# A change to a kernel

A Trainium2 kernel in raw Bass. Each change is traced through the code before it is run; then its result is given, and at the end why.

## The inputs

From the reference program:

~~~python
kernel_name = 'mk_vit_tower_d2_tok_img4096_r4_0674cf'
~~~

The reference program's inputs, by name, type and shape:

~~~text
x: float32 [16, 128, 64, 2]
L0_tok_log_dt: float32 [128]
L0_tok_B: float32 [128, 64, 2]
L0_tok_inv_A_real: float32 [128, 64]
L0_tok_A_imag: float32 [128, 64]
L0_attn_Wq: float32 [1024, 1024]
L0_attn_Wk: float32 [1024, 256]
L0_attn_Wv: float32 [1024, 256]
L0_attn_Wo: float32 [1024, 1024]
L0_ffn_route_w: float32 [8, 1024]
L0_ffn_A: float32 [8, 16, 1024]
L0_ffn_Bw: float32 [8, 1024, 16]
L1_ffn_W_base: float32 [1024, 1024]
L1_ffn_b_base: float32 [1024]
L1_ffn_enc0: float32 [32, 1024]
L1_ffn_enc1: float32 [8, 1024]
L1_ffn_coefs0: float32 [3, 1024, 32]
L1_ffn_coefs1: float32 [3, 1024, 8]
L1_ffn_mask0: bool [3, 1024, 32]
L1_ffn_mask1: bool [3, 1024, 8]
~~~

## The kernel

This version passes the check below. Parts that the changes do not touch are left out, as marked.

~~~python
import math
from contextlib import ExitStack
import numpy as np
import concourse.bass as bass
from concourse import mybir
DEBUG = None
FLAG_FROM = 0.0
F32 = mybir.dt.float32
BF16 = mybir.dt.bfloat16
F32R = mybir.dt.float32r
U32 = mybir.dt.uint32
U8 = mybir.dt.uint8
# ... lines 13 to 19 left out
HEADS, KV, DH = 32, 8, 32
# ... lines 21 to 28 left out
LB = 128
LA = L // LB
HC = 8
NCH = T // HC
def s4d_phase(nc, d, cst, s4d_out, qbuf, wload):
    ctx = ExitStack()
    with ctx:
# ... lines 36 to 54 left out
        rnd = sb("rnd", [P, HC * LB])
# ... lines 56 to 68 left out
        s_dec = sem("s_dec"); s_qd = sem("s_qd"); s_g1 = sem("s_g1"); s_g2 = sem("s_g2"); s_g = sem("s_g"); s_mm = sem("s_mm")
        s_st = sem("s_st")
        NB_TR = 1 + C // 4 + C // 4 + LA // 4 + LA // 4
        with nc.Block() as block:
            @block.sync
            def _(sp):
# ... lines 75 to 82 left out
                def store(i):
                    for par in range(2):
                        sp.wait_ge(s_st, 4 * i + 2 * par + 2)
                        dst = s4d_out[:, :, bass.ds((i * 2 + par) * HC, HC), :].rearrange("c a t b -> (c a) (t b)")
                        sp.dma_start(dst, ST[:, par, :]).then_inc(d_st[par], 16)
# ... lines 88 to 97 left out
            def _(dve):
# ... lines 99 to 109 left out
                dve.wait_ge(s_exp1, 1)
                link(V.tensor_scalar(dtAr[:, :], Ar[:, :], dt[:, 0:1], -1.0, ALU.mult, ALU.mult))
                V.tensor_tensor(dec[:, :, :], dtAr[:, :].unsqueeze(1).to_broadcast([P, LA, N]),
                                avec[:, :].unsqueeze(2).to_broadcast([P, LA, N]), ALU.mult).then_inc(s_rate, 1)
                link(V.tensor_scalar(th[:, :], Aim[:, :], dt[:, 0:1], None, ALU.mult))
                link(V.tensor_scalar(th[:, :], th[:, :], 1.0 / (2 * math.pi), None, ALU.mult))
                link(V.tensor_scalar(u[:, :], th[:, :], ROUND, ROUND, ALU.add, ALU.subtract))
                link(V.tensor_tensor(th[:, :], th[:, :], u[:, :], ALU.subtract))
                link(V.tensor_scalar(t128[:, :], th[:, :], float(LB), None, ALU.mult))
                link(V.tensor_scalar(u[:, :], t128[:, :], ROUND, ROUND, ALU.add, ALU.subtract))
                link(V.tensor_tensor(t128[:, :], t128[:, :], u[:, :], ALU.subtract))
                link(V.tensor_scalar(u[:, :], t128[:, :], 1.0 / LB, None, ALU.mult))
                link(V.tensor_tensor(ang[:, 1, :, :], u[:, :].unsqueeze(1).to_broadcast([P, LA, N]),
                                     avec[:, :].unsqueeze(2).to_broadcast([P, LA, N]), ALU.mult))
                link(V.tensor_scalar(ang[:, 0, :, :], ang[:, 1, :, :], 0.25, None, ALU.add))
                link(V.tensor_scalar(tmp[:, :, :, :], ang[:, :, :, :], ROUND, ROUND, ALU.add, ALU.subtract))
                V.tensor_tensor(ang[:, :, :, :], ang[:, :, :, :], tmp[:, :, :, :], ALU.subtract).then_inc(s_ang, 1)
                dve.wait_ge(s_exp2, 1)
                dve.wait_ge(s_sin, 1)
                link(V.tensor_tensor(zi[:, :], e1[:, :], sn[:, :], ALU.mult))
                link(V.tensor_scalar(e1[:, :], e1[:, :], 1.0, None, ALU.add))
                link(V.tensor_tensor(u[:, :], tnh[:, :], e1[:, :], ALU.mult))
                link(V.tensor_tensor(v[:, :], sh[:, :], sh[:, :], ALU.mult))
                link(V.tensor_scalar(v[:, :], v[:, :], -2.0, None, ALU.mult))
                link(V.tensor_tensor(zr[:, :], u[:, :], v[:, :], ALU.mult))
                link(V.tensor_tensor(zr[:, :], zr[:, :], u[:, :], ALU.add))
                link(V.tensor_tensor(zr[:, :], zr[:, :], v[:, :], ALU.add))
                link(V.tensor_scalar(Ar[:, :], Ar[:, :], -1.0, None, ALU.mult))
                link(V.tensor_tensor(u[:, :], Ar[:, :], Ar[:, :], ALU.mult))
                link(V.tensor_tensor(v[:, :], Aim[:, :], Aim[:, :], ALU.mult))
                link(V.tensor_tensor(den[:, :], u[:, :], v[:, :], ALU.add))
                link(V.reciprocal(den[:, :], den[:, :]))
                for out, a, b, op in ((qr, zr, zi, ALU.add), (qi, zi, zr, ALU.subtract)):
                    link(V.tensor_tensor(u[:, :], a[:, :], Ar[:, :], ALU.mult))
                    link(V.tensor_tensor(v[:, :], b[:, :], Aim[:, :], ALU.mult))
                    link(V.tensor_tensor(u[:, :], u[:, :], v[:, :], op))
                    link(V.tensor_tensor(out[:, :], u[:, :], den[:, :], ALU.mult))
                for out, a, b, op in ((wr, qr, qi, ALU.subtract), (wi, qi, qr, ALU.add)):
                    link(V.tensor_tensor(u[:, :], a[:, :], Bt[:, :, 0], ALU.mult))
                    link(V.tensor_tensor(v[:, :], b[:, :], Bt[:, :, 1], ALU.mult))
                    link(V.tensor_tensor(u[:, :], u[:, :], v[:, :], op))
                    link(V.tensor_scalar(out[:, :], u[:, :], 2.0, None, ALU.mult))
                link(V.tensor_tensor(ang[:, :, :, :], ang[:, :, :, :],
                                     dec[:, :, :].unsqueeze(1).to_broadcast([P, 2, LA, N]), ALU.mult))
                WR = wr[:, :].unsqueeze(1).to_broadcast([P, LA, N])
                WI = wi[:, :].unsqueeze(1).to_broadcast([P, LA, N])
                link(V.tensor_tensor(tmp[:, 0, :, :], ang[:, 0, :, :], WR, ALU.mult))
                link(V.tensor_tensor(tmp[:, 1, :, :], ang[:, 1, :, :], WI, ALU.mult))
                link(V.tensor_tensor(W1[:, :, :, 0], tmp[:, 0, :, :], tmp[:, 1, :, :], ALU.subtract))
                link(V.tensor_tensor(tmp[:, 0, :, :], ang[:, 1, :, :], WR, ALU.mult))
                link(V.tensor_tensor(tmp[:, 1, :, :], ang[:, 0, :, :], WI, ALU.mult))
                link(V.tensor_tensor(tmp[:, 0, :, :], tmp[:, 0, :, :], tmp[:, 1, :, :], ALU.add))
                link(V.tensor_scalar(W1[:, :, :, 1], W1[:, :, :, 0], -1.0, None, ALU.mult))
                for r in range(2):
                    link(V.tensor_scalar(W2[:, :, :, r], tmp[:, 0, :, :], -1.0, None, ALU.mult))
                    link(V.tensor_copy(Td[:, 0, :, r], th[:, :]))
                    link(V.tensor_copy(Td[:, 1, :, r], dtAr[:, :]))
                V.tensor_copy(u[:, 0:1], wr[:, 0:1]).then_inc(s_w, 1)
                dve.wait_ge(s_ev, NB_TR)
                def turns(i):
                    for k in range(HC):
                        last = V.tensor_scalar(Q[:, bass.ds(q_at(i) + k, 1), :], iota_b[:, :], TT[:, 0, bass.ds(i * HC + k, 1)],
                                               quarter[:, 0:1], ALU.mult, ALU.add)
                    last.then_inc(s_a1, 1)
                    dve.wait_ge(s_a1, 3 * i + 1)
                    chunk = Q[:, bass.ds(q_at(i), HC), :].rearrange("p t b -> p (t b)")
                    V.tensor_scalar(rnd[:, :], chunk, ROUND, ROUND, ALU.add, ALU.subtract).then_inc(s_a1, 1)
                    dve.wait_ge(s_a1, 3 * i + 2)
                    V.tensor_tensor(chunk, chunk, rnd[:, :], ALU.subtract).then_inc(s_a1, 1)
                    dve.wait_ge(s_a1, 3 * i + 3)
                    V.tensor_copy(rnd[:, 0:1], rnd[:, 1:2]).then_inc(s_turn, 1)
                with dve.Fori(0, NCH) as i:
                    turns(i)
                dve.wait_ge(s_qs, NCH)
                def mix(i):
                    for par in range(2):
                        k = i * 2 + par
                        if not (isinstance(i, int) and i == 0):
                            dve.wait_ge(s_mm, 4 * i + 2 * par - 2)
                        hs = bass.ds(k * HC, HC)
# ... lines 190 to 195 stand in the diff
                        V.tensor_tensor(G[:, par, :, :, :], G[:, par, :, :, :], G2[:, par, :, :, :], ALU.add).then_inc(s_g, 1)
                mix(0)
                with dve.Fori(1, NCH // 2) as i:
                    mix(i)
            @block.gpsimd
            def _(pool):
                pool.wait_ge(s_ev, NB_TR)
                def mix(i):
                    for par in range(2):
                        k = i * 2 + par
                        if not (isinstance(i, int) and i == 0):
                            pool.wait_ge(s_g, 2 * i + par - 1)
                        hs = bass.ds(k * HC, HC)
                        nc.gpsimd.tensor_tensor(G2[:, par, :, :, :], xsT[:, hs, :].unsqueeze(3).to_broadcast([P, HC, C, LA]),
                                                W2T[:, hs, :].unsqueeze(2).to_broadcast([P, HC, C, LA]), ALU.mult).then_inc(s_g2, 1)
                mix(0)
                with pool.Fori(1, NCH // 2) as i:
                    mix(i)
            @block.tensor
            def _(pe):
                pe.wait_ge(d_cst, 16 * len(cst))
                pe.wait_ge(s_xs, 1)
                bank = [0]
                def tr(srcs):
                    b = bank[0] % 8
                    if bank[0] >= 8:
                        pe.wait_ge(s_ev, bank[0] - 7)
                    for k, src in enumerate(srcs):
                        last = nc.tensor.transpose(ps[:, b, k * P:(k + 1) * P], src, ident[:, :])
                    last.then_inc(s_tr, 1)
                    bank[0] += 1
                for src in (X, XS):
                    for c in range(0, C, 4):
                        tr([src[:, c + k, :, :].rearrange("p n r -> p (n r)") for k in range(4)])
                pe.wait_ge(s_w, 1)
                tr([Td[:, k, :, :].rearrange("p n r -> p (n r)") for k in range(2)])
                for src in (W1, W2):
                    for a in range(0, LA, 4):
                        tr([src[:, a + k, :, :].rearrange("p n r -> p (n r)") for k in range(4)])
                def mm(i):
                    for par in range(2):
                        pe.wait_ge(s_qd, 2 * i + par + 1)
                        pe.wait_ge(s_g, 2 * i + par + 1)
                        for q in range(HC // 4):
                            if not (isinstance(i, int) and i == 0):
                                pe.wait_ge(s_st, 4 * i + 2 * par + q - 3)
                            for k in range(4):
                                h = q * 4 + k
                                last = nc.tensor.matmul(ps[:, par * 2 + q, k * P:(k + 1) * P],
                                                        G[:, par, h, :, :].rearrange("p c a -> p (c a)"),
                                                        Qd[:, par, h, :], start=True, stop=True)
                            last.then_inc(s_mm, 1)
                pe.wait_ge(s_ev, NB_TR)
                mm(0)
                with pe.Fori(1, NCH // 2) as i:
                    mm(i)
            @block.scalar
            def _(act):
                A = nc.scalar.activation
                act.wait_ge(d_par, 64)
                A(dt[:, :], logdt[:, :], ACT.Exp)
                A(Ar[:, :], invA[:, :], ACT.Exp).then_inc(s_exp1, 1)
                act.wait_ge(s_rate, 1)
                A(e1[:, :], dtAr[:, :], ACT.Exp)
                A(tnh[:, :], dtAr[:, :], ACT.Tanh, scale=0.5)
                A(dec[:, :, :], dec[:, :, :], ACT.Exp).then_inc(s_exp2, 1)
                act.wait_ge(s_ang, 1)
                A(sn[:, :], th[:, :], ACT.Sin, scale=TWO_PI)
                A(sh[:, :], th[:, :], ACT.Sin, scale=TWO_PI / 2)
                A(ang[:, :, :, :], ang[:, :, :, :], ACT.Sin, scale=TWO_PI).then_inc(s_sin, 1)
                bank = [0]
                def ev(dst, nb):
                    act.wait_ge(s_tr, bank[0] + 1)
                    A(dst, ps[:, bank[0] % 8, 0:nb * P].rearrange("p (k t) -> p k t", t=P), ACT.Copy).then_inc(s_ev, 1)
                    bank[0] += 1
                for dst in (xT, xsT):
                    for c in range(0, C, 4):
                        ev(dst[:, :, c:c + 4].rearrange("p t c -> p c t"), 4)
                ev(TT[:, :, :], 2)
                for dst in (W1T, W2T):
# ... lines 276 to 281 left out
                def decays(i):
                    for par in range(2):
                        k = i * 2 + par
                        if not (isinstance(i, int) and i == 0):
                            act.wait_ge(s_qd, 2 * i + par - 1)
                        for j in range(HC):
                            last = A(Ed[:, par, j, :], iota_b[:, :], ACT.Exp, scale=TT[:, 1, bass.ds(k * HC + j, 1)])
                        last.then_inc(s_dec, 1)
                def stage(i):
                    for par in range(2):
                        if not (isinstance(i, int) and i == 0):
                            act.wait_ge(d_st[par], 16 * i)
                        for q in range(HC // 4):
                            act.wait_ge(s_mm, 4 * i + 2 * par + q + 1)
                            A(ST[:, par, q * 512:(q + 1) * 512], ps[:, par * 2 + q, :], ACT.Copy).then_inc(s_st, 1)
# ... lines 297 to 307 left out
def attention_phase(nc, d, cst, s4d_out, HO, wraw, d_w):
    ctx = ExitStack()
    with ctx:
# ... lines 311 to 314 left out
        NG = HEADS // 4
# ... lines 316 to 340 left out
        with nc.Block() as block:
# ... lines 342 to 364 left out
            def _(pool):
# ... lines 366 to 369 left out
                    G.tensor_tensor(ve[:, :], mv[:, 1:2], eps[:, :], ALU.add).then_inc(s_rs, 1)
                    pool.wait_ge(s_rs, i * 2 + 1)
                    G.tensor_tensor(rs[:, :], ve[:, :], nhalf[:, :], ALU.pow).then_inc(s_rs, 1)
                def rope(i, m):
                    pool.wait_ge(s_rp, i * 3 + m + 1)
                    if m == 0:
                        wait(pool, s_tr, i, 3, 0)
                    w = slice(0, KVD) if m == 0 else slice(KVD + (m - 1) * 512, KVD + m * 512)
                    out = qk[:, w]
                    a, b = (x[:, m % 2, 0:512 if m else KVD] for x in (rp1, rp2))
                    if m:
                        out = out.rearrange("p (gi jj e) -> p jj gi e", gi=4, e=DH)
                        a, b = (x.rearrange("p (jj gi e) -> p jj gi e", gi=4, e=DH) for x in (a, b))
                    G.tensor_tensor(out, a, b, ALU.add).then_inc(s_qk, 1)
                def body(i, ahead):
                    rope(i, 0)
                    if ahead:
                        norm(i + 1)
                    rope(i, 1)
                    rope(i, 2)
                norm(0)
                low_parts(pool, G, 1)
                body(0, True)
                with pool.Fori(1, C - 1) as i:
                    body(i, True)
                body(C - 1, False)
            @block.vector
            def _(dve):
                V = nc.vector
                dve.wait_ge(d_c, 64)
                def stats(i):
                    dve.wait_ge(d_h, (i + 1) * 16)
                    V.bn_stats(st[:, 0, :], h3[:, bass.ds(i, 1), 0:512])
                    V.bn_stats(st[:, 1, :], h3[:, bass.ds(i, 1), 512:1024]).then_inc(s_ln, 1)
                    dve.wait_ge(s_ln, i + 1)
                    V.tensor_copy(nop[:, 0:1], eps[:, :])
                    V.bn_aggr(mv[:, :], st[:, :, :]).then_inc(s_mv, 1)
                def normalise(i):
                    dve.wait_ge(s_rs, i * 2 + 2)
                    wait(dve, s_tx, i, 2, 0)
                    V.tensor_scalar(xn[:, :], h3[:, bass.ds(i, 1), :], mv[:, 0:1], rs[:, 0:1], ALU.subtract, ALU.mult).then_inc(s_xn, 1)
                def rope(i, m):
                    dve.wait_ge(s_qkv, i * 3 + m + 1)
                    wait(dve, s_qk, i, 3, m - 1)
                    w = 512 if m else KVD
                    src = ps[:, B_Q + m % 2, 0:w].rearrange("p (h e) -> p h e", e=DH)
                    hd = w // DH
                    a, b = (x[:, m % 2, 0:w].rearrange("p (h e) -> p h e", e=DH) for x in (rp1, rp2))
                    if m == 0:
                        V.tensor_copy(vnew[:, :], ps[:, B_Q, w:2 * w]).then_inc(s_vn, 1)
                    V.tensor_tensor(a, src,
                                    cosr[:, :].unsqueeze(1).to_broadcast([P, hd, DH]), ALU.mult)
                    for half in range(2):
                        other = slice((1 - half) * 16, (1 - half) * 16 + 16)
                        own = slice(half * 16, half * 16 + 16)
                        last = V.tensor_tensor(b[:, :, own], src[:, :, other],
                                               sinr[:, own].unsqueeze(1).to_broadcast([P, hd, 16]), ALU.mult)
                    last.then_inc(s_rp, 1)
                def low_x(i):
                    wait(dve, s_qkv, i, 3, 0)
                    for half in range(2):
                        dve.wait_ge(s_txe, i * 2 + half + 1)
                        w = slice(4 * half, 4 * half + 4)
                        V.tensor_tensor(xlo[:, w, :].rearrange("p k t -> p (k t)"), ps[:, B_R + half, :],
                                        xhi[:, w, :].rearrange("p k t -> p (k t)").bitcast(F32), ALU.subtract).then_inc(s_xlo, 1)
                def values(i):
                    dve.wait_ge(s_vn, i + 1)
                    wait(dve, s_pv, i, NG, 0)
                    V.tensor_copy(Vt[:, :], vnew[:, :]).then_inc(s_v, 1)
                def maxima(i, g):
                    dve.wait_ge(s_sc, i * NG + g + 1)
                    V.tensor_reduce(mx[:, g % 2, :], ps[:, B_S + g % 2, :].rearrange("p (h k) -> p h k", k=T), AX.X, ALU.max).then_inc(s_mx, 1)
                    dve.wait_ge(s_mx, i * NG + g + 1)
                    V.tensor_scalar(mx[:, g % 2, :], mx[:, g % 2, :], -SCALE, None, ALU.mult).then_inc(s_nmx, 1)
                def probabilities(i, g):
                    dve.wait_ge(s_exp, i * NG + g + 1)
                    V.reciprocal(rsum[:, g % 2, :], rsum[:, g % 2, :]).then_inc(s_rc, 1)
                    dve.wait_ge(s_rc, i * NG + g + 1)
                    for j in range(4):
                        last = V.tensor_scalar(pr[:, g % 2, j, :], pr[:, g % 2, j, :], rsum[:, g % 2, j:j + 1], None, ALU.mult)
# ... lines 450 to 462 stand in the diff
                        if ahead and s == 5:
                            normalise(i + 1)
                        if first and s == 6:
                            rope(i, 1)
                    if ahead:
                        low_x(i + 1)
                    if first:
                        values(i)
                stats(0)
                normalise(0)
                low_parts(dve, V, 0)
                low_x(0)
                body(0, True, False, True)
                body(1, True, True, True)
                with dve.Fori(2, C - 1) as i:
                    body(i, True, True, True)
                body(C - 1, True, True, False)
                body(C, False, True, False)
            @block.tensor
            def _(pe):
                M = nc.tensor.matmul
                def transpose_x(i, peeled):
                    pe.wait_ge(s_xn, i + 1)
                    for half in range(2):
                        if not peeled:
                            pe.wait_ge(s_rev, i * 6 - 2 + half)
                        for k in range(4):
                            last = nc.tensor.transpose(ps[:, B_R + half, k * P:(k + 1) * P], xn[:, (4 * half + k) * P:(4 * half + k + 1) * P], ident[:, :])
                        last.then_inc(s_tx, 1)
                def transpose_qk(i, m, ahead):
                    pe.wait_ge(s_qk, i * 3 + m + 1)
                    if m == 0:
                        wait(pe, s_rev, i, 6, 0)
                    elif m == 1:
                        pe.wait_ge(s_xlo, i * 2 + 2)
                    elif ahead:
                        pe.wait_ge(s_xlo, i * 2 + 3)
                    else:
                        pe.wait_ge(s_rev, i * 6 + 4)
                    blocks = range(2) if m == 0 else range(4 * m - 2, 4 * m + 2)
                    for q, blk in enumerate(blocks):
                        last = nc.tensor.transpose(ps[:, B_R + m % 2, q * P:(q + 1) * P], qk[:, blk * P:(blk + 1) * P], ident[:, :])
                    last.then_inc(s_tr, 1)
                def project(i, steps, split):
                    for step in steps:
                        m, k = divmod(step, KC)
                        if k == 0:
                            if m == 0:
                                wait(pe, s_rp, i, 3, 0)
                                pe.wait_ge(s_xlo, i * 2 + 2)
                            if m == 1:
                                wait(pe, s_rp, i, 3, -1)
                            if m == 2:
                                pe.wait_ge(s_rp, i * 3 + 1)
                        if split and k % 4 == 0:
                            pe.wait_ge(s_wlo[k // 4], m + 1)
                        out, n = ps[:, B_Q + m % 2, :], slice(m * 512, m * 512 + 512)
                        M(out, xhi[:, k, :], whi[:, k, n], start=(k == 0), stop=False)
                        M(out, xhi[:, k, :], wlo[:, k, n], start=False, stop=False)
                        last = M(out, xlo[:, k, :], whi[:, k, n], start=False, stop=(k == KC - 1))
                        if k == KC - 1:
                            last.then_inc(s_qkv, 1)
                def scores(i, g):
                    if g == 0:
                        pe.wait_ge(s_rev, i * 6 + 6)
                    wait(pe, s_exp, i, NG, g - 1)
                    out = ps[:, B_S + g % 2, :]
                    M(out, identb[:, :], mask[:, :], start=True, stop=False)
                    M(out, qT[:, g // 4, g % 4, :], kT[:, g // 4, :, :].rearrange("p j t -> p (j t)"), start=False, stop=True).then_inc(s_sc, 1)
                def probsT(i, g):
                    pe.wait_ge(s_pn, i * NG + g + 1)
                    wait(pe, s_pte, i, NG, g)
                    for j in range(4):
                        last = nc.tensor.transpose(ps[:, B_PT, j * T:(j + 1) * T], pr[:, g % 2, j, :], ident[:, :])
                    last.then_inc(s_pt, 1)
                def values(i, g):
                    pe.wait_ge(s_pte, i * NG + g + 1)
                    wait(pe, s_pve, i, NG, g)
# ... lines 541 to 547 stand in the diff
                            probsT(i - 1, s - 2)
                        if second and s < NG and s > 0:
                            scores(i - 1, s)
                        if first:
# ... lines 552 to 563 stand in the diff
                        transpose_qk(i, 2, ahead)
                pe.wait_ge(d_c, 64)
                transpose_x(0, True)
                body(0, True, False, True)
                body(1, True, True, True)
                with pe.Fori(2, C - 1) as i:
                    body(i, True, True, True)
                body(C - 1, True, True, False)
                body(C, False, True, False)
            @block.scalar
            def _(act):
                A = nc.scalar.activation
                def evict_x(i):
                    wait(act, s_qkv, i, 3, 0)
                    for half in range(2):
                        act.wait_ge(s_tx, i * 2 + half + 1)
                        A(xhi[:, 4 * half:4 * half + 4, :].rearrange("p k t -> p (k t)"), ps[:, B_R + half, :], ACT.Copy).then_inc(s_txe, 1)
                def high_parts():
                    act.wait_ge(d_w, 48)
                    for m in range(3):
                        for j in range(2):
                            k, n = slice(4 * j, 4 * j + 4), slice(m * 512, m * 512 + 512)
                            A(whi[:, k, n], wraw[:, k, n], ACT.Copy).then_inc(s_whi, 1)
                def evict_qk(i, m):
                    act.wait_ge(s_tr, i * 3 + m + 1)
                    if m == 0:
                        wait(act, s_sc, i, NG, 0)
                        for jj in range(4):
                            rows = slice(32 * jj, 32 * jj + 32)
                            A(kT[rows, :, jj, :], ps[rows, B_R, 0:2 * T].rearrange("p (j t) -> p j t", t=T), ACT.Copy).then_inc(s_rev, 1)
                    else:
                        A(qT[:, m - 1, :, :].rearrange("p g t -> p (g t)"), ps[:, B_R + m % 2, :], ACT.Copy).then_inc(s_rev, 1)
                def exps(i, g):
                    act.wait_ge(s_nmx, i * NG + g + 1)
                    wait(act, s_pt, i, NG, g - 1)
                    for j in range(4):
                        last = A(pr[:, g % 2, j, :], ps[:, B_S + g % 2, j * T:(j + 1) * T], ACT.Exp, bias=mx[:, g % 2, j:j + 1], scale=SCALE,
                                 accum_out=rsum[:, g % 2, j:j + 1])
                    last.then_inc(s_exp, 1)
                def evict_pT(i, g):
                    act.wait_ge(s_pt, i * NG + g + 1)
                    wait(act, s_pv, i, NG, g - 1)
                    A(pT[:, g % 2, :], ps[:, B_PT, :], ACT.Copy).then_inc(s_pte, 1)
                def outputs(i, g):
                    act.wait_ge(s_pv, i * NG + g + 1)
                    for jj in range(4):
                        rows = slice(32 * jj, 32 * jj + 32)
                        last = A(h3[rows, bass.ds(i, 1), g * T:(g + 1) * T], ps[rows, B_PV, jj * T:(jj + 1) * T], ACT.Copy)
                    last.then_inc(s_pve, 1)
                def body(i, first, second, ahead):
# ... lines 614 to 625 stand in the diff
                        evict_x(i + 1)
                    if first:
                        evict_qk(i, 2)
                act.wait_ge(s_zero, 1)
                high_parts()
                evict_x(0)
                body(0, True, False, True)
                body(1, True, True, True)
                with act.Fori(2, C - 1) as i:
                    body(i, True, True, True)
                body(C - 1, True, True, False)
                body(C, False, True, False)
def lora_phase(nc, d, cst, s4d_out, HO, wo, adapt, up):
    ctx = ExitStack()
    with ctx:
        sb = lambda name, shape, dt=F32: ctx.enter_context(nc.sbuf_tensor(name, shape, dt))
        sem = lambda name: ctx.enter_context(nc.semaphore(name))
        ident, eps, nhalf = cst["ident"], cst["eps"], cst["nhalf"]
        h3 = HO[:, :].rearrange("p (c l) -> p c l", l=L)
        EA = E + E * R
        down = sb("down", [P, L]); route = sb("route", [E, L]); upr = sb("upr", [P, KC, E, R])
        iota8 = sb("iota8", [P, E])
        h0 = sb("h0", [P, L]); oc = sb("oc", [P, L]); xn = sb("xn2", [P, L]); xT = sb("xT2", [P, KC, T])
        st = sb("st2", [P, 2, 6]); mv = sb("mv2", [P, 2]); ve = sb("ve3", [P, 1]); rs = sb("rs2", [P, 1]); nop = sb("nop2", [P, 4])
        ra = sb("ra", [P, EA]); top = sb("top", [P, 8]); at = sb("at", [P, 8], U32); atf = sb("atf", [P, 1])
        rw = sb("rw", [P, E]); wh = sb("wh", [P, E, R]); whT = sb("whT", [P, T])
        ps = ctx.enter_context(nc.psum_tensor("ps2", [P, 8, 512], F32))
        B_O, B_TN, B_UP, B_RA, B_WH = 2, 4, 4, 6, 7
        d_c = sem("d_c2"); d_wo = sem("d_wo"); d_h = sem("d_h2")
        s_str = sem("s_str"); s_sev = sem("s_sev")
        s_oc = sem("s_oc"); s_to = sem("s_to"); s_toe = sem("s_toe"); s_tn = sem("s_tn"); s_tne = sem("s_tne"); s_wo = sem("s_wo"); s_res = sem("s_res"); s_ln = sem("s_ln2"); s_mv = sem("s_mv2")
        s_rs = sem("s_rs2"); s_xn = sem("s_xn2"); s_ra = sem("s_ra"); s_rae = sem("s_rae"); s_top = sem("s_top"); s_wh = sem("s_wh")
        s_wht = sem("s_wht"); s_whe = sem("s_whe"); s_up = sem("s_up"); s_out = sem("s_out2")
        def wait(eng, s, i, per, extra):
            if late_enough(i, per, extra):
                eng.wait_ge(s, count(i, per, extra))
        with nc.Block() as block:
            @block.sync
            def _(sp):
                src = d["L0_attn_Wo"].rearrange("(jh jj gi e) n -> jj e jh gi n", jh=2, jj=4, gi=4)
                for jj in range(4):
                    for jh in range(2):
                        sp.dma_start(wo[32 * jj:32 * jj + 32, 4 * jh:4 * jh + 4, :], src[jj, :, jh, :, :]).then_inc(d_wo, 16)
                sp.dma_start(down[:, :], d["L0_ffn_A"].rearrange("e r n -> (e r) n")).then_inc(d_c, 16)
                sp.dma_start(route[:, :], d["L0_ffn_route_w"]).then_inc(d_c, 16)
                sp.dma_start(iota8[:, :], d["iota_b"][:, 0:E]).then_inc(d_c, 16)
                for k in range(KC):
                    sp.dma_start(upr[:, k, :, :], d["L0_ffn_Bw"][:, k * P:(k + 1) * P, :].rearrange("e o r -> o e r")).then_inc(d_c, 16)
                def load(c):
                    sp.dma_start(h0[:, :].rearrange("p (a b) -> p a b", b=LB),
                                 s4d_out[bass.ds(c, 1), :, :, :].rearrange("o a t b -> t (o a) b")).then_inc(d_h, 16)
                load(0)
                with sp.Fori(1, C) as c:
                    sp.wait_ge(s_res, c * 2)
                    load(c)
                sp.wait_ge(d_h, C * 16)
            @block.gpsimd
            def _(pool):
                def own(i):
                    wait(pool, s_wo, i, 2, 0)
                    nc.gpsimd.tensor_copy(oc[:, :], h3[:, bass.ds(i, 1), :]).then_inc(s_oc, 1)
                own(0)
                def body(i, ahead):
                    if ahead:
                        own(i + 1)
                    pool.wait_ge(s_mv, i + 1)
                    nc.gpsimd.tensor_tensor(ve[:, :], mv[:, 1:2], eps[:, :], ALU.add).then_inc(s_rs, 1)
                    pool.wait_ge(s_rs, i * 2 + 1)
                    nc.gpsimd.tensor_tensor(rs[:, :], ve[:, :], nhalf[:, :], ALU.pow).then_inc(s_rs, 1)
                with pool.Fori(0, C - 1) as i:
                    body(i, True)
                body(C - 1, False)
            @block.vector
            def _(dve):
                V = nc.vector
                dve.wait_ge(d_c, 16 * (3 + KC))
                def residual(i, half):
                    w = slice(half * 512, half * 512 + 512)
                    if half == 0:
                        dve.wait_ge(d_h, i * 16 + 16)
# ... lines 706 to 742 left out
                def body(i, first, second):
                    if second:
                        choose(i - 1)
                    if first:
# ... lines 747 to 749 left out
                    if second:
                        finish(i - 1)
                    if first:
# ... lines 753 to 758 left out
            def _(pe):
# ... lines 760 to 780 left out
                def body(i, first, second):
                    if second:
# ... lines 783 to 791 left out
                    if first:
                        output(i, 0)
                    if second:
# ... lines 795 to 797 left out
                    if first:
                        output(i, 1)
                    if second:
# ... lines 801 to 809 left out
            def _(act):
# ... lines 811 to 817 left out
                def body(i, first, second):
                    if second:
# ... lines 820 to 838 left out
def correlation_phase(nc, d, cst, HO, vals, idxs, means, rstds):
    ctx = ExitStack()
    with ctx:
# ... lines 842 to 865 left out
        with nc.Block() as block:
# ... lines 867 to 871 left out
            def _(pool):
# ... lines 873 to 900 left out
                def body(g, first, second):
                    for k in range(TG):
                        if first:
                            norm(g * TG + k)
                            odd(g * TG + k, k)
                        if second and k >= 1:
                            keep((g - 1) * TG + k - 1, k - 1)
                    if second:
                        keep((g - 1) * TG + TG - 1, TG - 1)
                    if first:
# ... lines 911 to 917 left out
            def _(dve):
# ... lines 919 to 953 left out
                def body(g, first, second):
                    for k in range(TG):
                        if first:
                            fold_tile(g * TG + k, k)
                        if second and k >= 1:
                            largest((g - 1) * TG + k - 1, k - 1)
                    if second:
# ... lines 961 to 967 left out
            def _(pe):
# ... lines 969 to 1006 left out
                def body(g, first, second):
                    for k in range(TG):
                        if first:
                            transposes(g * TG + k, k)
                        if second:
# ... lines 1012 to 1014 left out
                    if first:
# ... lines 1016 to 1022 left out
            def _(act):
                A = nc.scalar.activation
                def body(g, first, second):
                    for k in range(TG):
                        if first:
# ... lines 1028 to 1034 left out
                        if second:
# ... lines 1036 to 1039 left out
                    if first:
# ... lines 1041 to 1472 left out
~~~

## The check

Each version is built for the chip and then run in the instruction-level simulator with its race detector on. The run must end, and the outputs must be finite and agree with the reference within bounds. A version can fail by a data race, a semaphore race, a deadlock, NaN or inf, wrong values, a read of memory that it has not written, or a refusal by the build. The simulator fills memory that was never written with NaN and refuses most reads of bytes that still belong to an earlier tile. The race detector takes semaphore waits and drains, with what follows from them, as order. Queue order serves between TensorE's matmuls and transposes, except in the row-tile case below; on another engine it does not order a compute instruction's write after an earlier compute instruction's read, whatever the distance. It also counts as data races, when nothing orders them, two engines on one PSUM bank and 32-partition quadrant, reads included; two matmuls from different row tiles of one tiling mode into one bank and quadrant; and two Pool instructions in which different Q7 cores both read or both write the same 16 partitions, the cores being counted from each operand's start partition. A wait on an engine's compute instruction covers its earlier compute instructions. Most reads of SBUF or PSUM bytes last written under another tensor's name are refused, padding included.

## Change 1, to the kernel above

~~~diff
--- before.py
+++ after.py
@@ -190,6 +190,7 @@
                         V.tensor_tensor(G[:, par, :, :, :], xT[:, hs, :].unsqueeze(3).to_broadcast([P, HC, C, LA]),
                                         W1T[:, hs, :].unsqueeze(2).to_broadcast([P, HC, C, LA]), ALU.mult).then_inc(s_g1, 1)
                         dve.wait_ge(s_dec, k + 1)
+                        V.tensor_copy(rnd[:, 0:1], rnd[:, 1:2])
                         V.tensor_tensor(Qd[:, par, :, :], Q[:, bass.ds(q_at(k), HC), :], Ed[:, par, :, :], ALU.mult).then_inc(s_qd, 1)
                         dve.wait_ge(s_g1, k + 1)
                         dve.wait_ge(s_g2, k + 1)
@@ -450,13 +451,13 @@
                     last.then_inc(s_pn, 1)
                 def body(i, first, second, ahead):
                     for s in range(NG + 2):
+                        if second and 1 <= s <= NG:
+                            probabilities(i - 1, s - 1)
                         if second and s < NG:
                             maxima(i - 1, s)
-                        if second and 1 <= s <= NG:
-                            probabilities(i - 1, s - 1)
                         if first and s == NG + 1:
                             rope(i, 2)
-                        if first and s == 3:
+                        if first and s == 2:
                             rope(i, 0)
                         if ahead and s == 4:
                             stats(i + 1)
@@ -541,7 +542,7 @@
                     if g == 0:
                         pe.wait_ge(s_v, i + 1)
                     M(ps[:, B_PV, :], Vt[:, (g // 4) * P:(g // 4 + 1) * P], pT[:, g % 2, :], start=True, stop=True).then_inc(s_pv, 1)
-                STEPS = [0, 3, 6, 9, 11, 14, 16, 18, 21, 24, 24]
+                STEPS = [0, 4, 8, 10, 12, 14, 16, 18, 20, 24, 24]
                 def body(i, first, second, ahead):
                     for s in range(NG + 2):
                         if second and s >= 2:
@@ -552,12 +553,12 @@
                             project(i, range(STEPS[s], STEPS[s + 1]), not second)
                         if second and s == 0:
                             scores(i - 1, 0)
+                        if first and s == NG + 1:
+                            transpose_qk(i, 1, ahead)
                         if second and s >= 2:
                             values(i - 1, s - 2)
                         if first and s == NG:
                             transpose_qk(i, 0, ahead)
-                        if first and s == NG + 1:
-                            transpose_qk(i, 1, ahead)
                     if ahead:
                         transpose_x(i + 1, False)
                     if first:
@@ -614,12 +615,14 @@
                     for s in range(NG + 2):
                         if second and s >= 2:
                             evict_pT(i - 1, s - 2)
+                        if first and s == NG + 1:
+                            evict_qk(i, 0)
                         if second and s >= 3:
                             outputs(i - 1, s - 3)
                         if second and s < NG:
                             exps(i - 1, s)
-                        if first and s >= NG:
-                            evict_qk(i, s - NG)
+                        if first and s == NG + 1:
+                            evict_qk(i, 1)
                     if second:
                         outputs(i - 1, NG - 1)
                     if ahead:
~~~

### Trace

1. Hunks in order.
 a. s4d DVE `mix`: new `V.tensor_copy(rnd[:, 0:1], rnd[:, 1:2])` between the `s_dec` wait and the `Qd` multiply; touches `rnd`, no increment.
 b. Attention DVE: `probabilities(i-1, s-1)` now before `maxima(i-1, s)`; `pr`, `rsum`, `mx`, `s_exp`, `s_pn`, `s_nmx`.
 c. DVE `rope(i, 0)` from s=3 to s=2; `s_qkv`, `s_qk`, `s_rp`, `vnew`, bank B_Q.
 d. PE `STEPS` changes; B_Q banks, `s_qkv`.
 e. PE `transpose_qk(i, 1)` moves before `values` at s=9; bank B_R+1, `qk`, `s_tr`.
 f. ACT `evict_qk(i, 0)` from s=8 to s=9 after `evict_pT`; `evict_qk(i, 1)` stays last in s=9; `kT`, `s_rev`.

2. Hunk a, first copy (i=0, par=0). `rnd` is fp32 SBUF and was written under that name by `turns`, so the operand is legal and initialised. The last earlier accesses in `turns(7)`: the `tensor_scalar` writing `rnd` and the subtract reading it are covered by `dve.wait_ge(s_a1, 3*i+2)` and `3*i+3`. Then comes `V.tensor_copy(rnd[:, 0:1], rnd[:, 1:2]).then_inc(s_turn, 1)`, writing column 0. Next is `dve.wait_ge(s_qs, NCH)`. The producer of `s_qs` and the waiter on `s_turn` are left out, so whether this first copy is ordered is not settled here.

3. Hunk a, second copy. DVE stream for k=0 then k=1: G(0) mult [s_g1=1], wait s_dec≥1, copy A, Qd(0) [s_qd=1], wait s_g1≥1, wait s_g2≥1, add [s_g=1], G(1) mult [s_g1=2], wait s_dec≥2, copy B. A and B both write `rnd[:, 0:1]`. Does any wait between them cover A?
 - `s_g1≥1` names G(0), issued before A.
 - `s_g2≥1` is Pool `mix(0)`, par 0, which waited only on `s_ev`.
 - The `s_mm` wait is skipped for i=0.
 - `s_dec≥2` is ACT `decays(0)`, par 1, whose `s_qd` wait is skipped for i=0. ACT lines 276 to 281 are left out; the printed lines give no path from A.
 - `s_g1≥2` would cover A, but it comes after B.
 Queue order counts only on TensorE, so A and B are two unordered writes of the same bytes, on every schedule.

4. Later trips. At k=2, `s_g1≥2` (G(1), issued after A but before B) does not cover B. `s_mm≥2` follows `s_qd≥1`, `s_g≥1` and `s_dec≥3` follows `s_qd≥1`, all k=0. So copy k+1 is never ordered after copy k, up to the last chunk. In `turns` the same copy is also followed by the next trip's full write of `rnd`, but there `dve.wait_ge(s_a1, 3*i+1)` on later instructions stands between them. `mix` has no such wait.

5. Hunk b. NG=8. `probabilities(g=s-1)` needs ACT `exps(s-1)`, which needs `maxima(s-1)` from the previous DVE step, and `s_pt` for group s-3. PE issues `probsT(s-2)` before `scores(s)`; it needs `s_pn` of group s-2, given at DVE step s-1. No cycle. Write of `mx[g%2]` after the read by `exps(g-2)`: `scores(g)` waits on `s_exp` with extra g-1, then `s_sc`. `rsum` reuse by `exps(g+2)` follows `s_pt` of group g. Both hold.

6. Hunks c, d. KC=8 follows from 1024/128 and the final 24=3·8. Step 7 ends m=0 in PE s=1 (4..7), so `s_qkv≥3i+1` is met for DVE s=2. PE s=2, step 8: `wait(pe, s_rp, i, 3, -1)`, from the previous body. Step 15 ends m=1 in s=5, before DVE `rope(i,1)` at s=6. Step 16 at s=6 needs `s_rp≥3i+1`, given at s=2. Step 23 in s=8 precedes `rope(i,2)` at s=9. `vnew` overwrite: `s_qkv` for i follows PE's `s_xlo≥2i+2`, but DVE `values(i-1)` is issued after `low_x(i)`; the cover comes through `maxima(i-1,2)`'s own `s_mx` wait earlier in s=2. In body 0 no earlier read exists.

7. Hunks e, f. PE s=8: probsT(6), project 20..23, values(6), `transpose_qk(0)` [s_tr=3i+1]. s=9: probsT(7), `transpose_qk(1)` [3i+2], values(7). `s_tr` order stays 0, 1, 2. `transpose_qk(1)` needs `s_qk≥3i+2`: Pool `rope(i,1)` after `norm(i+1)` (DVE stats, s=4) and DVE s=6; both are earlier. ACT s=9: evict_pT(7), evict_qk(0) [s_rev 6i+1..4], outputs(6), evict_qk(1) [6i+5]. PE values(7) needs `s_pte` from evict_pT(7) and `s_pve` from outputs(6), which sits behind evict_qk(0); that needs only `s_tr≥3i+1` and `s_sc≥8i`, both past. `transpose_x(i+1)` waits 6i+4 and 6i+5, matching. B_R+1 is freed by `s_xlo≥2i+2`. These hunks neither block nor race.

8. Weighing. The attention reorderings close on printed waits. `s4d_phase` runs first, and its new copy repeats a write of `rnd[:, 0:1]` on DVE with no covering wait between par 0 and par 1 of `mix(0)`. The values are harmless, but the expected first failure is a data race on `rnd`.

Verdict before the run: it fails with a data race (chance of passing: 24 in 100).

### Result

The version failed with a data race.

~~~text
RaceCondition: Single-core race (core 0)
WRITE(rnd) without proper synchronization with prior op WRITE(rnd) which is DVE instruction #238, but this WRITE is only synchronized with DVE instructions through #237.
Prior Instruction I-382 : DVE TensorCopy wait:S[s_dec]>=1 out=[dt.float32@rnd_set:[[1024, 128], [1, 1]]] in=[dt.float32@rnd_set+1:[[1024, 128], [1, 1]]] 
Current Instruction I-389 : DVE TensorCopy wait:S[s_dec]>=2 out=[dt.float32@rnd_set:[[1024, 128], [1, 1]]] in=[dt.float32@rnd_set+1:[[1024, 128], [1, 1]]] 
~~~

## Trying a fix

Step 3 found it: #238 (I-382, `s_dec`>=1) is copy A, and I-389 (`s_dec`>=2) is copy B, covered only through #237, the G(0) multiply. A wait covering each copy before the next is missing; `s_qd`, on the multiply right behind it, supplies that with the copy kept in place.

~~~diff
--- before.py
+++ after.py
@@ -193,4 +193,5 @@
                         V.tensor_copy(rnd[:, 0:1], rnd[:, 1:2])
                         V.tensor_tensor(Qd[:, par, :, :], Q[:, bass.ds(q_at(k), HC), :], Ed[:, par, :, :], ALU.mult).then_inc(s_qd, 1)
+                        dve.wait_ge(s_qd, k + 1)
                         dve.wait_ge(s_g1, k + 1)
                         dve.wait_ge(s_g2, k + 1)
~~~

Chunk k's multiply raises `s_qd` to k + 1, so the new wait is always met and covers the copy before it, in both parities and across loop trips. Only DVE increments `s_qd`, and its next increment follows the wait, so no semaphore race arises. The first copy drew no message. The remaining risk is a fault hidden in the attention reordering, but its printed waits appear to close: `vnew`, `kT`, `mx` and the B_R banks stay ordered. Chance of passing: 90 in 100.

The patched version passed the check.

The wait on `s_qd` puts a real order between each copy and the next, and the pass bears it out. The value that the copies store does not change. That #237 is the `G` multiply is inferred from instruction order, and "Only DVE increments `s_qd`" rests partly on left-out lines. No attention hunk was tested alone, and the patched version was not run on a chip.

## Why change 1 failed

The deciding rule comes from the check: off TensorE, queue order does not order these writes, and a wait on a compute instruction covers it and the earlier compute instructions of its engine. The same copy in `turns` was protected by `dve.wait_ge(s_a1, 3 * i + 1)`; `mix` did not write `rnd` before the change.

By the code, only the checker objects: `mix` never writes column 1, so both copies store the same value.

The trace in hindsight. Step 3 decided it. Step 2 is wrong in one number: the last trip is `turns(15)`, not `turns(7)`. A 512-column score bank holds four heads of `T` columns, so T=128 and NCH = T // HC = 16. The argument of that step does not depend on the number.

The result settles step 2's doubt: the first copy was not reported against the last copy of `turns`, likely ordered through `s_qs`. It also settles step 3's caveat: the left-out ACT lines give no path between the first two copies.

Step 4's "never ordered" rests on the left-out order of `decays` and `stage` on ACT; a `stage` wait on `s_mm` could order later pairs (not run). Steps 5 to 7 assumed the unprinted `count` formula and inferred KC=8. The patched version keeps those hunks and passes, so the simulator found no fault in them together.

To carry over. When a dummy copy is added on a non-TensorE engine, treat its destination as a real write. Check that a wait or a drain stands between it and the next write of those bytes, within a trip as well as between trips, and in peeled first trips where waits are skipped. The wait may name the copy or a later compute instruction of the same engine, or reach it through another engine's waits.
